# A change to a kernel

A Trainium2 kernel in Tile for eight cores. Each change is traced through the code before it is run; then its result is given, and at the end why.

## The inputs

From the reference program:

~~~python
kernel_name = 'mk_decoder_preln_d1_seqx_r2_f0b5b6'
~~~

The reference program's inputs, by name, type and shape, before any split over the cores:

~~~text
x: bfloat16 [2, 2048, 512]
ctx_1024: bfloat16 [2, 77, 512]
L0_attn_W_q: bfloat16 [512, 512]
L0_attn_W_k: bfloat16 [512, 512]
L0_attn_W_v: bfloat16 [512, 512]
L0_attn_W_o: bfloat16 [512, 512]
L0_ffn_weights: bfloat16 [512, 512]
L0_ffn_scale: bfloat16 [512]
L0_ffn_bias: bfloat16 [512]
~~~

## The kernel

This version passes the check below.

~~~python
import ml_dtypes
import numpy as np
import concourse.bass as bass
from concourse import mybir
B, S, D, H, DK, FC = 2, 2048, 512, 16, 32, 77
EPS = 1e-5
GELU_A = 0.044715
GELU_C = 1.5957691216057308
RC = 4.25
NPT = 18
NQ = 256
XCH = tuple((g, 0, 512) for g in range(4))
OWNER = {0: (0, 0), 1: (0, 256), 2: (1, 0), 3: (1, 256), 4: (2, 0), 5: (2, 256), 6: (3, 0), 7: (3, 256)}
LAST = len(XCH) - 1
BLOCKS = [(0, (0, 1)), (1, (0, 1)), (0, (2,)), (1, (2,)), (0, (3,)), (1, (3,)), (2, (0, 1, 2, 3)), (3, (0, 1, 2, 3))]
BLOCKS += [(c, (4, 5)) for c in range(4)] + [(c, (6, 7)) for c in range(4)] + [(c, tuple(range(8))) for c in range(4, 8)]
def input_shard_spec():
    heads = (("core_b", "hbm"), None)
    return {
        "x": ("core_a", None, None),
        "ctx_1024": ("core_a", None, None),
        "L0_attn_W_q": heads,
        "L0_attn_W_k": heads,
        "L0_attn_W_v": heads,
    }
def _tables():
    inv = 1.0 / 10000.0 ** (np.arange(0, DK, 2, dtype=np.float32) / DK)
    ang = np.arange(S, dtype=np.float32)[None, :] * inv[:, None].astype(np.float32)
    cos = np.repeat(np.cos(ang), 2, axis=0)
    sin = np.repeat(np.sin(ang), 2, axis=0)
    sin[0::2] *= -1.0
    t = np.stack([np.tile(cos, (4, 1)), np.tile(sin, (4, 1))], axis=1)
    t = t.reshape(128, 2, 4, 512).transpose(2, 0, 1, 3)
    return np.ascontiguousarray(t).astype(np.float16)
class Clock:
    LAT = 0.2
    def __init__(self):
        self.t = {"pe": 0.0, "act": 0.0, "dve": 0.0, "pool": 0.0}
        self.mode = None
    def op(self, eng, cost, ready=0.0):
        start = max(self.t[eng], ready + self.LAT)
        self.t[eng] = start + cost
        return self.t[eng]
    def pe(self, cols, mode, ready=0.0):
        start = max(self.t["pe"] + (0.11 if mode != self.mode else 0.0), ready + self.LAT)
        self.mode = mode
        self.t["pe"] = start + cols / 1950.0
        return self.t["pe"]
def kernel(tc, ins, outs):
    nc = tc.nc
    bf, f32, f16, i32 = mybir.dt.bfloat16, mybir.dt.float32, mybir.dt.float16, mybir.dt.int32
    AF, ALU, ET = mybir.ActivationFunctionType, mybir.AluOpType, mybir.EngineType
    x, ctx = ins["x"], ins["ctx_1024"]
    out = outs[0]
    group = [list(range(8))]
    ck = Clock()
    rope_d = nc.inline_tensor(_tables(), name="rope_tables")
    cst = np.zeros((128, 256), np.float32)
    cst[:, :128] = np.eye(128)
    cst[np.arange(128), 128 + (np.arange(128) ^ 1)] = 1.0
    cst_d = nc.inline_tensor(cst.astype(ml_dtypes.bfloat16), name="const_mats")
    pid_pe = nc.tensor.partition_id()
    pid_sp = nc.sync.partition_id()
    slot0 = nc.tensor.snap((pid_pe // 4) * 4)
    tok0 = nc.sync.snap((pid_sp % 4) * 128)
    with (
        tc.manual_schedule(engines={ET.PE, ET.Activation, ET.DVE, ET.Pool, ET.SP}),
        tc.sbuf_pool(name="const", bufs=1) as cp,
        tc.sbuf_pool(name="xin", bufs=2) as xp,
        tc.sbuf_pool(name="work", bufs=2) as wp,
        tc.sbuf_pool(name="once", bufs=1) as w1,
        tc.sbuf_pool(name="big", bufs=4) as bp,
        tc.sbuf_pool(name="od", bufs=4) as odp,
        tc.sbuf_pool(name="pt", bufs=NPT // 2) as pp,
        tc.psum_pool(name="ops", bufs=1) as ops,
        tc.psum_pool(name="mps", bufs=2) as mps,
    ):
        sps_pool = tc.psum_pool(name="sps", bufs=1)
        sps = sps_pool.__enter__()
        V_, A_, G_, T_ = nc.vector, nc.scalar, nc.gpsimd, nc.tensor
        xg = [bp.tile([128, 4, 512], bf, name="xg") for grp in range(4)]
        rope = [cp.tile([128, 2, 512], f16, name=f"rope{grp}") for grp in range(4)]
        cmat = cp.tile([128, 256], bf, name="cmat")
        ident, pswap = cmat[:, 0:128], cmat[:, 128:256]
        wraw = {nm: cp.tile([128, 512], bf, name=f"w{nm}") for nm in ("q", "k", "v")}
        A_.preload_act_table_set("natural_log_exp_and_others")
        def load_w(nm):
            nc.sync.dma_start(out=wraw[nm][:], in_=ins[f"L0_attn_W_{nm}"][:, :])
        for n in range(4):
            nc.sync.dma_start(out=xg[0][:, n, :], in_=x[0, n * 128 : (n + 1) * 128, :])
            if n == 0:
                nc.sync.dma_start(out=cmat[:], in_=cst_d[:, :])
        load_w("q")
        load_w("k")
        nc.sync.dma_start(out=rope[0][:], in_=rope_d[0])
        load_w("v")
        for grp in range(1, 4):
            nc.sync.dma_start(
                out=xg[grp][:],
                in_=x[0, grp * 512 : (grp + 1) * 512, :].rearrange("(n p) d -> p n d", p=128),
            )
            nc.sync.dma_start(out=rope[grp][:], in_=rope_d[grp])
        wo_raw = cp.tile([128, 4, 512], bf, name="wo_raw")
        nc.sync.dma_start(out=wo_raw[:], in_=ins["L0_attn_W_o"][:, :].rearrange("(n p) d -> p n d", p=128))
        wf_raw = cp.tile([128, 4, 512], bf, name="wf_raw")
        nc.sync.dma_start(out=wf_raw[:], in_=ins["L0_ffn_weights"][:, :].rearrange("(n p) d -> p n d", p=128))
        ctx_sb = cp.tile([FC, 512], bf, name="ctx_sb")
        nc.sync.dma_start(out=ctx_sb[:], in_=ctx[0, :, :])
        fscale = cp.tile([128, 4], bf, name="fscale")
        with nc.allow_non_contiguous_dma("small per-row scale"):
            nc.sync.dma_start(out=fscale[:], in_=ins["L0_ffn_scale"][:].rearrange("(n p) -> p n", p=128))
        biasb = cp.tile([128, 512], bf, name="biasb")
        nc.sync.dma_start(out=biasb[:], in_=ins["L0_ffn_bias"][:].unsqueeze(0).to_broadcast([128, 512]))
        xown = []
        for j, (grp, qo, nq) in enumerate(XCH):
            t = cp.tile([128, 512], bf, name=f"xown{j}")
            nc.sync.dma_start(out=t[:], in_=x[0, bass.ds(tok0 + grp * 512 + qo, 128), :])
            xown.append(t)
        dummy = cp.tile([128, 512], bf, name="dummy")
        V_.memset(dummy[:], 0.5)
        epsc = cp.tile([128, 1], f32, name="epsc")
        V_.memset(epsc[:], EPS)
        ones = cp.tile([128, 32], bf, name="ones")
        V_.memset(ones[:], 1.0)
        neghalf = cp.tile([128, 4], f32, name="neghalf")
        G_.memset(neghalf[:], -0.5)
        wtile = ops.tile([128, 2, NQ], f32, name="O")
        def warm(n):
            for _ in range(n):
                T_.matmul(wtile[:].rearrange("p a b -> p (a b)"), dummy[:, 0:128], dummy[:], start=True, stop=True)
        warm(8)
        xT = [cp.tile([128, 4, 512], bf, name=f"xT{grp}") for grp in range(4)]
        KT = [cp.tile([128, 512], bf, name=f"K{g}") for g in range(4)]
        QT = [cp.tile([128, 512], bf, name=f"Q{g}") for g in range(4)]
        V = [cp.tile([128, 4, 128], bf, name=f"V{grp}") for grp in range(4)]
        mv = [cp.tile([128, 4, 2], f32, name=f"mv{grp}") for grp in range(4)]
        nb = [cp.tile([128, 4], f32, name=f"nb{grp}") for grp in range(4)]
        rs = [cp.tile([128, 4], f32, name=f"rs{grp}") for grp in range(4)]
        def stats(grp, lo, hi):
            st = wp.tile([128, 2, 6], f32, name="st")
            for n in range(lo, hi):
                V_.bn_stats(st[:, n - lo, :], xg[grp][:, n, :])
            for n in range(lo, hi):
                V_.bn_aggr(mv[grp][:, n, :], st[:, n - lo, :])
        wT = {}
        def score_tile(three):
            return sps.tile([128, 3, 512], f32, name="s3") if three else sps.tile([128, 2, 512], f32, name="s2")
        def wtrans(nm):
            ps = score_tile(nm == "q")
            v = ps[:, 0:2, :].rearrange("p a b -> p (a b)").rearrange("p (d n) -> p d n", n=256)
            for dt in range(4):
                T_.matmul(v[:, dt, :], wraw[nm][:, dt * 128 : (dt + 1) * 128], cmat[:], start=True, stop=True)
            wT[nm] = cp.tile([128, 4, 256], bf, name=f"wT{nm}")
            return v, wT[nm]
        def ln_exp(grp, lo, hi):
            lv = wp.tile([128, 4], f32, name="lv")
            A_.activation(lv[:, lo:hi], mv[grp][:, lo:hi, 1], AF.Ln, bias=epsc[:, 0:1])
            A_.activation(rs[grp][:, lo:hi], lv[:, lo:hi], AF.Exp, scale=-0.5)
        xh = {}
        st23 = cp.tile([128, 2, 6], f32, name="st23")
        def normalise_x(eng, grp, n):
            t = wp.tile([128, 512], bf, name=f"xh{n % 2}")
            if eng is V_:
                V_.tensor_scalar(t[:], xg[grp][:, n, :], mv[grp][:, n, 0:1], rs[grp][:, n : n + 1], ALU.subtract, ALU.mult)
            else:
                G_.tensor_scalar(t[:], xg[grp][:, n, :], rs[grp][:, n : n + 1], nb[grp][:, n : n + 1], ALU.mult, ALU.add)
            xh[grp, n] = t
        def neg_mean_rstd(grp, lo, hi):
            G_.tensor_tensor(out=nb[grp][:, lo:hi], in0=mv[grp][:, lo:hi, 0], in1=rs[grp][:, lo:hi], op=ALU.mult)
            G_.tensor_scalar(nb[grp][:, lo:hi], nb[grp][:, lo:hi], -1.0, 0.0, ALU.mult, ALU.add)
        def group_rstd(grp, lo, hi):
            ve = wp.tile([128, 4], f32, name="ve")
            G_.tensor_scalar(ve[:, lo:hi], mv[grp][:, lo:hi, 1], 1.0, EPS, ALU.mult, ALU.add)
            G_.tensor_tensor(out=rs[grp][:, lo:hi], in0=ve[:, lo:hi], in1=neghalf[:, lo:hi], op=ALU.pow)
            neg_mean_rstd(grp, lo, hi)
        def rope_add(grp, t, dst, sl):
            r = wp.tile([128, 2, 256], bf, name="tt")
            V_.tensor_tensor(out=r[:], in0=t, in1=rope[grp][:, :, sl], op=ALU.mult)
            V_.tensor_tensor(out=dst[:, sl], in0=r[:, 0, :], in1=r[:, 1, :], op=ALU.add)
        def project(nm, t, grp, sl):
            for half in range(2):
                for dt in range(4):
                    T_.matmul(t[:, half, :], wT[nm][:, dt, half * 128 : half * 128 + 128], xT[grp][:, dt, sl], start=dt == 0, stop=dt == 3)
        def bank(t, i):
            return t[:, i, :].rearrange("p (a b) -> p a b", a=2)
        ha, hb = slice(0, 256), slice(256, 512)
        stats(0, 0, 2)
        ln_exp(0, 0, 2)
        psq, tq = wtrans("q")
        V_.bn_stats(st23[:, 0, :], xg[0][:, 2, :])
        normalise_x(V_, 0, 0)
        normalise_x(V_, 0, 1)
        A_.activation(tq[:], psq, AF.Copy)
        x01 = mps.tile([128, 2, 4, 128], bf, name="m")
        for n in range(2):
            for dt in range(4):
                T_.transpose(x01[:, n, dt, :], xh[0, n][:, dt * 128 : (dt + 1) * 128], ident)
        psk, tk = wtrans("k")
        A_.activation(tk[:], psk, AF.Copy)
        warm(3)
        V_.bn_stats(st23[:, 1, :], xg[0][:, 3, :])
        for n in range(2):
            V_.bn_aggr(mv[0][:, 2 + n, :], st23[:, n, :])
        group_rstd(0, 2, 4)
        for n in range(2):
            V_.tensor_copy(xT[0][:, :, n * 128 : (n + 1) * 128], x01[:, n, :, :])
        t2 = score_tile(True)
        t3 = score_tile(False)
        project("q", bank(t2, 0), 0, ha)
        normalise_x(V_, 0, 2)
        normalise_x(V_, 0, 3)
        rope_add(0, bank(t2, 0), QT[0], ha)
        project("k", bank(t3, 0), 0, ha)
        x23 = mps.tile([128, 2, 4, 128], bf, name="m")
        for n in range(2):
            for dt in range(4):
                T_.transpose(x23[:, n, dt, :], xh[0, 2 + n][:, dt * 128 : (dt + 1) * 128], ident)
        A_.activation(xT[0][:, :, 256:512].rearrange("p d (n t) -> p n d t", n=2), x23[:], AF.Copy)
        rope_add(0, bank(t3, 0), KT[0], ha)
        stats(1, 0, 2)
        group_rstd(1, 0, 2)
        ck.t.update(pe=0.0, act=0.0, dve=1.5, pool=1.5)
        k_ready = [0.0] + [1e9] * 7
        q_ready = [0.0] + [1e9] * 7
        v_ready = [1e9] * 8
        s_ready = [0.0, 0.0, 2.5] + [1e9] * 5
        psum = {"free": 0.0, "last": 0.0}
        def released(e):
            psum["free"], psum["last"] = psum["last"], e
            return e
        def evac(cost, e):
            return released(ck.op("dve", cost, e))
        def rotary_q(grp):
            p1 = mps.tile([128, 512], f32, name="m")
            for dt in range(4):
                if dt == 2:
                    yield 0.0, 1024, "hold"
                T_.matmul(p1[:], wT["q"][:, dt, 0:128], xT[grp][:, dt, :], start=dt == 0, stop=dt == 3)
                e = ck.pe(512, "f")
            ps = wp.tile([128, 512], bf, name="p1s")
            V_.tensor_copy(ps[:], p1[:])
            e = evac(0.65, e)
            t1 = wp.tile([128, 512], bf, name="t1")
            V_.tensor_tensor(out=t1[:], in0=ps[:], in1=rope[grp][:, 0, :], op=ALU.mult)
            ck.op("dve", 0.4)
            yield e, 512
            p2 = mps.tile([128, 512], f32, name="m")
            T_.matmul(p2[:], pswap, ps[:], start=True, stop=True)
            e = ck.pe(512, "f", e)
            t2 = wp.tile([128, 512], bf, name="t2")
            V_.tensor_tensor(out=t2[:], in0=p2[:], in1=rope[grp][:, 1, :], op=ALU.mult)
            e = evac(0.65, e)
            V_.tensor_tensor(out=QT[grp][:], in0=t1[:], in1=t2[:], op=ALU.add)
            e = ck.op("dve", 0.45)
            q_ready[2 * grp] = q_ready[2 * grp + 1] = e
        def v_half(hg):
            grp, o = hg // 2, 2 * (hg % 2)
            yield 0.0, 512
            ps = mps.tile([128, 2, 128], f32, name="m")
            for n in range(2):
                if n:
                    yield 0.0, 512, "hold"
                for dt in range(4):
                    T_.matmul(ps[:, n, :], xT[grp][:, dt, (o + n) * 128 : (o + n + 1) * 128], wT["v"][:, dt, :], start=dt == 0, stop=dt == 3)
                e = ck.pe(512, "f")
            V_.tensor_copy(V[grp][:, o : o + 2, :], ps[:])
            v_ready[hg] = evac(0.4, e)
        def rstd_of(hg):
            grp, o = hg // 2, 2 * (hg % 2)
            stats(grp, o, o + 2)
            group_rstd(grp, o, o + 2)
            s_ready[hg] = ck.op("pool", 1.3, ck.op("dve", 1.4))
        def normalised(hg, eng):
            grp, o = hg // 2, 2 * (hg % 2)
            for n in range(o, o + 2):
                normalise_x(eng, grp, n)
                e = ck.op("dve", 0.35, s_ready[hg]) if eng is V_ else ck.op("pool", 0.75, s_ready[hg])
            return e
        def turned(hg, e):
            grp, o = hg // 2, 2 * (hg % 2)
            yield e, 512
            ps = mps.tile([128, 4, 256], bf, name="m")
            for n in range(2):
                if n:
                    yield e, 512, "hold"
                for dt in range(4):
                    T_.transpose(ps[:, dt, n * 128 : (n + 1) * 128], xh[grp, o + n][:, dt * 128 : (dt + 1) * 128], ident)
                e2 = ck.pe(512, "f", e)
            V_.tensor_copy(xT[grp][:, :, o * 128 : o * 128 + 256], ps[:])
            x_ready[hg] = evac(0.65, e2)
        def rotated(nm, hg, pool):
            grp, o = hg // 2, 2 * (hg % 2)
            sl = slice(o * 128, o * 128 + 256)
            dst = KT[grp] if nm == "k" else QT[grp]
            if pool is mps:
                yield x_ready[hg], 1024
            else:
                yield x_ready[hg], 1024, "hold"
            pk = pool.tile([128, 2, 256], f32, name="m" if pool is mps else "O")
            for half in range(2):
                if half:
                    yield 0.0, 1024, "hold"
                for dt in range(4):
                    T_.matmul(pk[:, half, :], wT[nm][:, dt, half * 128 : half * 128 + 128], xT[grp][:, dt, sl], start=dt == 0, stop=dt == 3)
                e = ck.pe(1024, "f", x_ready[hg])
            rope_add(grp, pk[:], dst, sl)
            e = ck.op("dve", 0.65, e)
            if pool is mps:
                released(e)
            (k_ready if nm == "k" else q_ready)[hg] = ck.op("dve", 0.3)
        def keys(hg):
            yield from rotated("k", hg, mps)
        x_ready = [0.0] * 8
        def first_task():
            yield 0.3, 1024
            pk = mps.tile([128, 2, 256], f32, name="m")
            project("k", pk, 0, hb)
            e = ck.pe(2048, "f")
            rope_add(0, pk[:], KT[0], hb)
            evac(0.65, e)
            k_ready[1] = ck.op("dve", 0.3, e)
            e2 = normalised(2, G_)
            yield 0.3, 1024, "hold"
            pq = ops.tile([128, 2, NQ], f32, name="O")
            project("q", pq, 0, hb)
            e = ck.pe(2048, "f")
            rope_add(0, pq[:], QT[0], hb)
            q_ready[1] = ck.op("dve", 0.95, e)
            rstd_of(3)
            yield from turned(2, e2)
            n3 = normalised(3, G_)
            yield from rotated("k", 2, ops)
            yield from turned(3, n3)
            yield from rotated("k", 3, ops)
            rstd_of(4)
            yield from rotated("q", 2, mps)
            n4 = normalised(4, G_)
            yield from rotated("q", 3, ops)
            yield 0.0, 512
            ps = mps.tile([128, 4, 128], bf, name="m")
            for dt in range(4):
                T_.transpose(ps[:, dt, :], wraw["v"][:, dt * 128 : (dt + 1) * 128], ident)
            wT["v"] = cp.tile([128, 4, 128], bf, name="wTv")
            V_.tensor_copy(wT["v"][:], ps[:])
            e = evac(0.4, ck.pe(512, "f"))
            rstd_of(5)
            yield e, 0
            yield from v_half(0)
            yield from v_half(1)
            yield from turned(4, n4)
            n5 = normalised(5, G_)
            yield from v_half(2)
            yield from keys(4)
            rstd_of(6)
            yield from v_half(3)
            yield from turned(5, n5)
            n6 = normalised(6, G_)
            yield from v_half(4)
            yield from keys(5)
            rstd_of(7)
            yield from turned(6, n6)
            n7 = normalised(7, G_)
            yield from v_half(5)
            yield from keys(6)
            yield from turned(7, n7)
            yield from v_half(6)
            yield from keys(7)
            yield from v_half(7)
        def q_task(grp):
            yield 0.0, 1024
            yield from rotary_q(grp)
        late = {}
        def evac_t(dst, src, cols):
            V_.tensor_copy(dst, src)
            return evac(0.065 + cols * 0.52 / 1000, ck.t["pe"])
        def wo_task():
            woT = bp.tile([128, 4, 512], bf, name="xg")
            for g in range(4):
                yield 0.0, 512
                ps = mps.tile([128, 4, 128], bf, name="m")
                for m in range(4):
                    T_.transpose(ps[:, m, :], wo_raw[:, m, g * 128 : (g + 1) * 128], ident)
                ck.pe(512, "f")
                evac_t(woT[:, g, :], ps[:].rearrange("p a b -> p (a b)"), 512)
            late["woT"] = woT
        def wf_task():
            sg = bp.tile([128, 4, 512], bf, name="xg")
            sm = cp.tile([128, 4], f32, name="sgm")
            sst = cp.tile([128, 4, 6], f32, name="sst")
            smv = cp.tile([128, 4, 2], f32, name="smv")
            fs = cp.tile([128, 4], f32, name="fs32")
            V_.tensor_copy(fs[:], fscale[:])
            for n in range(4):
                G_.tensor_scalar(sg[:, n, :], wf_raw[:, n, :], 0.0, 2.0, ALU.is_ge, ALU.mult)
                e = ck.op("pool", 2.1)
                yield e, 0
            for n in range(4):
                V_.bn_stats(sst[:, n, :], sg[:, n, :])
                ck.op("dve", 0.65)
                yield ck.t["dve"], 0
            for n in range(4):
                V_.bn_aggr(smv[:, n, :], sst[:, n, :])
            V_.tensor_copy(sm[:], smv[:, :, 0])
            for n in range(4):
                V_.tensor_scalar(sg[:, n, :], sg[:, n, :], sm[:, n : n + 1], fs[:, n : n + 1], ALU.subtract, ALU.mult)
                e = ck.op("dve", 0.33)
                if n % 2:
                    yield ck.t["dve"], 0
            wfT = bp.tile([128, 4, 512], bf, name="xg")
            for dt in range(4):
                yield e, 512
                ps = mps.tile([128, 4, 128], bf, name="m")
                for n in range(4):
                    T_.transpose(ps[:, n, :], sg[:, n, dt * 128 : (dt + 1) * 128], ident)
                ck.pe(512, "f")
                evac_t(wfT[:, dt, :], ps[:].rearrange("p a b -> p (a b)"), 512)
            late["wfT"] = wfT
        def ctx_task():
            cm = cp.tile([FC, 1], f32, name="cm")
            cc = w1.tile([FC, 512], bf, name="cc")
            V_.tensor_reduce(out=cm[:], in_=ctx_sb[:], axis=mybir.AxisListType.X, op=ALU.add)
            V_.tensor_scalar(cm[:], cm[:], 1.0 / 512.0, None, ALU.mult)
            V_.tensor_scalar(cc[:], ctx_sb[:], cm[:, 0:1], None, ALU.subtract)
            yield ck.op("dve", 1.2), 512
            cT = cp.tile([128, 4, FC], bf, name="cT")
            ps = mps.tile([128, 4, 128], bf, name="m")
            for dt in range(4):
                T_.transpose(ps[:, dt, 0:FC], cc[:, dt * 128 : (dt + 1) * 128], ident[0:FC, 0:FC])
            ck.pe(512, "f")
            evac_t(cT[:], ps[:, :, 0:FC], 4 * FC)
            late["cT"] = cT
        fin = {}
        def tmp(shape, dt, final, name):
            return (fin["pool"] if final else mps).tile(shape, dt, name=name if final else "m")
        def row_rstd(src, n, final):
            st = (w1 if final else wp).tile([128, 6], f32, name="lst" + "f" * final)
            V_.bn_stats(st[:n], src)
            m = (w1 if final else wp).tile([128, 2], f32, name="lmv" + "f" * final)
            V_.bn_aggr(m[:n], st[:n])
            e = ck.op("dve", 0.75)
            r = (w1 if final else wp).tile([128, 1], f32, name="lrs" + "f" * final)
            ve = (w1 if final else wp).tile([128, 1], f32, name="lve" + "f" * final)
            G_.tensor_scalar(ve[:n], m[:n, 1:2], 1.0, EPS, ALU.mult, ALU.add)
            G_.tensor_tensor(out=r[:n], in0=ve[:n], in1=neghalf[:n, 0:1], op=ALU.pow)
            return r, ck.op("pool", 0.9, e)
        def transposed(src, n, final):
            ps = tmp([128, 4, 128], bf, final, "fxt")
            for dt in range(4):
                T_.transpose(ps[:, dt, :n], src[:n, dt * 128 : (dt + 1) * 128], ident[:n, :n])
            e = ck.pe(512, "f")
            xt = (w1 if final else wp).tile([128, 4, 128], bf, name="lxt" + "f" * final)
            if final:
                A_.activation(xt[:, :, :n], ps[:, :, :n], AF.Copy)
            else:
                V_.tensor_copy(xt[:, :, :n], ps[:, :, :n])
                e = evac(0.4, e)
            return xt, e
        def tail(j, rcv, ready, final):
            grp, qo, nq = XCH[j]
            n = nq // 4
            yield ready, 1024
            wo = tmp([128, 512], f32, final, "fwo")
            if final:
                T_.matmul(wo[:n], ident[:n, :n], xown[j][:], start=True, stop=False)
            for g in range(4):
                if g == 2 and not final:
                    yield 0.0, 1024, "hold"
                T_.matmul(wo[:n], rcv[:, bass.ds(slot0 + g, 1), :], late["woT"][:, g, :], start=g == 0 and not final, stop=g == 3)
                e = ck.pe(512, "f", ready)
            x1 = (w1 if final else wp).tile([128, 512], bf, name="x1" + "f" * final)
            if final:
                A_.activation(x1[:n], wo[:n], AF.Copy)
                r, er = row_rstd(wo[:n], n, final)
            else:
                V_.tensor_tensor(out=x1[:n], in0=wo[:n], in1=xown[j][:], op=ALU.add)
                e = evac(0.65, e)
                r, er = row_rstd(x1[:n], n, final)
            yield e, 512
            xt, e = transposed(x1, n, final)
            yield e, 400
            hp = tmp([128, FC], f32, final, "fsm")
            for dt in range(4):
                T_.matmul(hp[:n], xt[:, dt, :n], late["cT"][:, dt, :], start=dt == 0, stop=dt == 3)
            e = ck.pe(400, "f", e)
            g = (w1 if final else wp).tile([128, FC], bf, name="g" + "f" * final)
            if final or fin.get("gelu"):
                A_.activation(g[:n], hp[:n], AF.Gelu_apprx_tanh, scale=r[:n, 0:1])
                e = max(e, er) + 0.5
                released(e)
            else:
                h = wp.tile([128, FC], f32, name="h")
                V_.tensor_scalar(h[:n], hp[:n], r[:n, 0:1], None, ALU.mult)
                evac(0.15, max(e, er))
                u = wp.tile([128, FC], f32, name="u")
                V_.tensor_tensor(out=u[:n], in0=h[:n], in1=h[:n], op=ALU.mult)
                V_.scalar_tensor_tensor(out=u[:n], in0=u[:n], scalar=1.0 / GELU_A, in1=h[:n], op0=ALU.add, op1=ALU.mult)
                e = ck.op("dve", 0.5)
                while ck.t["act"] < e and not state.get("drain"):
                    yield max(e - 2.5, ck.t["pe"] + 0.15), 0
                A_.activation(u[:n], u[:n], AF.Exp, scale=-GELU_C * GELU_A)
                e = ck.op("act", 0.15, e)
                V_.tensor_scalar(u[:n], u[:n], 1.0, None, ALU.add)
                V_.reciprocal(u[:n], u[:n])
                V_.tensor_tensor(out=g[:n], in0=u[:n], in1=h[:n], op=ALU.mult)
                e = ck.op("dve", 1.0, e)
            if final:
                op = tmp([128, 512], f32, final, "fop")
                T_.matmul(op[:n], ident[:n, :n], x1[:n], start=True, stop=False)
            yield e, 128
            gp = tmp([128, 128], bf, final, "fsm")
            T_.transpose(gp[:FC, :n], g[:n], ident[:n, :n])
            gT = (w1 if final else wp).tile([128, 128], bf, name="gT" + "f" * final)
            V_.tensor_copy(gT[:FC, :n], gp[:FC, :n])
            e = evac(0.15, ck.pe(128, "f", e))
            yield e, 512
            if not final:
                op = tmp([128, 512], f32, final, "fop")
            T_.matmul(op[:n], gT[:FC, :n], ctx_sb[:], start=not final, stop=True)
            e = ck.pe(512, "f", e)
            x2 = (w1 if final else wp).tile([128, 512], bf, name="x2" + "f" * final)
            if final:
                A_.activation(x2[:n], op[:n], AF.Copy)
                r, er = row_rstd(op[:n], n, final)
            else:
                V_.tensor_tensor(out=x2[:n], in0=op[:n], in1=x1[:n], op=ALU.add)
                e = evac(0.65, e)
                r, er = row_rstd(x2[:n], n, final)
            yield e, 512
            xt, e = transposed(x2, n, final)
            yield e, 1024
            parts_ = 2 if final else 1
            w = 512 // parts_
            for part in range(parts_):
                cs = slice(part * w, part * w + w)
                yp = tmp([128, 512], f32, final, ("fwo", "fxt")[part] if final else "m")
                for dt in range(4):
                    if dt == 2 and not final:
                        yield 0.0, 1024, "hold"
                    T_.matmul(yp[:n, :w], xt[:, dt, :n], late["wfT"][:, dt, cs], start=dt == 0, stop=dt == 3)
                    e = ck.pe(w, "f", e)
                y = (w1 if final else wp).tile([128, 512], bf, name="y" + "f" * final)
                V_.scalar_tensor_tensor(out=y[:n, :w], in0=yp[:n, :w], scalar=r[:n, 0:1], in1=biasb[:n, cs], op0=ALU.mult, op1=ALU.add)
                evac(0.65, max(e, er))
                V_.tensor_scalar(y[:n, :w], y[:n, :w], 100.0, -100.0, ALU.min, ALU.max)
                yo = xp.tile([128, w], bf, name=f"yo{w}")
                V_.tensor_tensor(out=yo[:], in0=x2[:n, cs], in1=y[:n, :w], op=ALU.add)
                ck.op("dve", 0.6)
                if final:
                    ev = bp.tile([128, 8, 256], bf, name="xg")
                else:
                    ev = w1.tile([128, 8, 512], bf, name="ev")
                with tc.collective(replica_groups=group, shared_outs=[ev[:]], sems=1) as cc:
                    cc.remote_dma_broadcast_einops(ev[:], yo[:], remote_sem=cc.sems[0], repeat="R p f -> S p R f")
                    cc.wait_inc(cc.sems[0], 16, acquire=[ev[:]])
                t0 = grp * 512 + qo
                for b in range(2):
                    nc.sync.dma_start(out=out[b, t0 : t0 + nq, cs].rearrange("(r p) f -> p r f", p=n), in_=ev[:, 4 * b : 4 * b + 4, :])
        def warm_tail(k):
            if "warm" not in fin:
                fin["warm"] = fin["pool"].tile([128, 512], f32, name="fwarm")
            for _ in range(k):
                T_.matmul(fin["warm"][:], dummy[:, 0:128], dummy[:], start=True, stop=True)
        def pool_reciprocal(o, e):
            z = odp.tile([128, NQ], f32, name="rz")
            t = w1.tile([128, NQ], f32, name="rt")
            V_.tensor_scalar(z[:].bitcast(i32), o.bitcast(i32), 0x7FFFFFFF, None, ALU.bitwise_xor)
            e = ck.op("dve", 0.33, e)
            mul = lambda a, b, c: G_.tensor_tensor(out=a, in0=b, in1=c, op=ALU.mult)
            mul(t[:], o, z[:])
            G_.tensor_scalar(t[:], t[:], 1.0, -2.0 * RC, ALU.mult, ALU.add)
            mul(z[:], z[:], t[:])
            mul(t[:], o, z[:])
            G_.tensor_scalar(t[:], t[:], 1.0, 2.0 * RC * RC, ALU.mult, ALU.add)
            mul(z[:], z[:], t[:])
            return z, ck.op("pool", 3.5, e)
        snd = {}
        def normalise(c, o, e):
            X, off = OWNER[c]
            key, n = X, 128
            if X == LAST:
                key, off, n = c, 0, 64
            if key not in snd:
                snd[key] = xp.tile([128, 8, n], bf, name=f"snd{n}")
            dst = [snd[key][:, lo + off // n : lo + (off + NQ) // n, :].rearrange("p a b -> p (a b)") for lo in (0, 4)]
            if c < 7 and c != 5:
                w, e = pool_reciprocal(o[:, 1, :], e)
                G_.tensor_tensor(out=w[:], in0=o[:, 0, :], in1=w[:], op=ALU.mult)
                for d in dst:
                    G_.tensor_scalar(d, w[:], -1.0 / RC**4, 0.0, ALU.mult, ALU.add)
                e = ck.op("pool", 1.5, e)
            else:
                r = w1.tile([128, NQ], f32, name="rcp")
                if c < 7:
                    V_.reciprocal(r[:], o[:, 1, :])
                    e = ck.op("dve", 1.7, e)
                else:
                    lr = w1.tile([128, NQ], f32, name="lr")
                    A_.activation(lr[:], o[:, 1, :], AF.Ln)
                    A_.activation(r[:], lr[:], AF.Exp, scale=-1.0)
                    e = ck.op("act", 0.75, e)
                    A_.preload_act_table_set("gelu_apprx_tanh_and_others")
                    fin["gelu"] = True
                V_.tensor_tensor(out=dst[0], in0=o[:, 0, :], in1=r[:], op=ALU.mult)
                V_.tensor_copy(dst[1], dst[0])
                e = ck.op("dve", 0.55, e)
            return e
        rcvs = {}
        def exchange(X, c, e):
            if X not in rcvs:
                rcvs[X] = xp.tile([128, 8, 128], bf, name="rcv")
            src, dst = snd[X if X < LAST else c], rcvs[X][:]
            if X == LAST:
                dst = rcvs[X][:, :, (c - 6) * 64 : (c - 5) * 64]
            with tc.collective(replica_groups=group, shared_outs=[dst], sems=1) as cc:
                cc.remote_dma_broadcast_einops(dst, src[:], remote_sem=cc.sems[0], rearrange="R p S f -> S p R f")
                cc.wait_inc(cc.sems[0], 16, acquire=[dst])
            if left[X] == 0:
                tasks.append(tail(X, rcvs[X], e + 2.5, X == LAST))
        tasks = [first_task(), q_task(2), wo_task(), ctx_task(), wf_task(), q_task(3)]
        Ptile, exp_end = {}, {}
        avq = []
        state = {"O": None, "o_free": 0.0, "width": 1}
        od, begun = {}, set()
        left = {X: sum(len(k) for c, k in BLOCKS if OWNER[c][0] == X) for X in range(len(XCH))}
        parts = {c: sum(1 for d, _ in BLOCKS if d == c) for c, _ in BLOCKS}
        active = []
        def heads():
            while len(active) < state["width"] and tasks:
                advance([tasks.pop(0), None], new=True)
            held = [a for a in active if len(a[1]) > 2]
            return held or active
        def advance(a, new=False):
            try:
                a[1] = next(a[0])
                if new:
                    active.append(a)
            except StopIteration:
                if not new:
                    active.remove(a)
        def ready_at(a):
            w = a[1]
            return w[0] if len(w) > 2 or w[1] == 0 else max(w[0], psum["free"])
        def av_ready(c, kp, first, last):
            e = max(exp_end[c, kp], v_ready[kp])
            return max(e, state["o_free"]) if first else e
        def emit_av():
            c, kp, first, last = avq.pop(0)
            e = av_ready(c, kp, first, last)
            X, off = OWNER[c]
            if first:
                state["O"] = ops.tile([128, 2, NQ], f32, name="O")
            O = state["O"]
            kg = kp // 2
            for which in range(2):
                for f in range(2):
                    kn = 2 * (kp % 2) + f
                    for h in range(4):
                        lhsT = V[kg][:, kn, 32 * h : 32 * h + 32] if which == 0 else ones[:]
                        T_.matmul(
                            O[32 * h : 32 * h + 32, which, :], lhsT, Ptile[c, kp, h][:, f, :],
                            start=first and f == 0 and which == 0, stop=last and f == 1, tile_position=(0, 32 * h), skip_group_check=True,
                        )
                    e2 = ck.pe(NQ, "c", e)
            if not last:
                left[X] -= 1
                return
            left[X] -= 1
            if c == 7:
                exchange(X, c, normalise(c, O, e2))
                return
            if c not in od:
                od[c] = odp.tile([128, 2, NQ], f32, name="od")
            if c in begun:
                V_.tensor_tensor(out=od[c][:], in0=O[:], in1=od[c][:], op=ALU.add)
            else:
                V_.tensor_copy(od[c][:], O[:])
            begun.add(c)
            state["o_free"] = e2 = ck.op("dve", 0.65, e2)
            parts[c] -= 1
            if parts[c] == 0:
                e2 = normalise(c, od[c], e2)
            if left[X] == 0 or c == 6 and parts[c] == 0:
                exchange(X, c, e2)
        def fill(limit, u1):
            kind = None
            while True:
                now = ck.t["pe"]
                if now >= limit:
                    return
                hs = heads()
                slack = SLACK
                fit = [a for a in hs if ready_at(a) + ck.LAT <= now + 0.05 and now + a[1][1] / 1950.0 + 0.1 <= limit + slack]
                av_ok = avq and av_ready(*avq[0]) + ck.LAT <= now + 0.05 and now + 0.64 <= limit + slack
                if kind == "av" and len(avq) <= 7:
                    fit = [a for a in fit if a[1][1] == 0 or len(a[1]) > 2]
                if kind == "f" and len(avq) <= 7:
                    av_ok = False
                if av_ok and len(avq) > (2 if u1 > 225 or any(v[3] and v[0] >= 5 for v in avq) else 5):
                    emit_av()
                    kind = "av"
                elif fit:
                    kind = "f" if fit[0][1][1] else kind
                    advance(fit[0])
                elif av_ok:
                    kind = "av"
                    emit_av()
                else:
                    nxt = [ready_at(a) for a in hs] + ([av_ready(*avq[0])] if avq else [])
                    nxt = [v for v in nxt if now < v + ck.LAT < limit]
                    if not nxt:
                        return
                    ck.t["pe"] = min(nxt) + ck.LAT
        SLACK = 0.6
        hist = []
        units = []
        for c, kps in BLOCKS:
            for kp in kps:
                for h in range(4):
                    units.append((c, kp, h, kp == kps[0], kp == kps[-1]))
        u1, nbatch = 0, 0
        while u1 < len(units):
            u0, size = u1, 2 if nbatch % 2 else 3
            u1, nbatch = u0 + size, nbatch + 1
            state["width"] = 2 if u0 >= 100 else 1
            batch = units[u0:u1]
            while True:
                need = max(max(k_ready[kp], q_ready[c]) for c, kp, _, _, _ in batch)
                now = ck.t["pe"]
                if need <= now + 0.3:
                    break
                hs = heads()
                if hs and ready_at(hs[0]) <= now + 0.05 and (need > 1e8 or now + hs[0][1][1] / 1950.0 <= need + 0.3):
                    advance(hs[0])
                elif avq and av_ready(*avq[0]) <= now and now + 0.65 <= need:
                    emit_av()
                else:
                    ck.t["pe"] = min([need] + [ready_at(a) for a in hs[:1] if ready_at(a) > now + 0.05])
            nb_ = len(batch)
            s = score_tile(size == 3)
            sv = s[:].rearrange("p b (f n) -> p b f n", f=2)
            for f in range(2):
                for i, (c, kp, h, _, _) in enumerate(batch):
                    kn = 2 * (kp % 2) + f
                    q = QT[c // 2][32 * h : 32 * h + 32, :]
                    q = q[:, NQ * (c % 2) : NQ * (c % 2) + NQ] if c < 6 else q.rearrange("k (r g p) -> k g r p", g=2, p=64)[:, c - 6]
                    T_.matmul(
                        sv[:, i, f, :], KT[kp // 2][32 * h : 32 * h + 32, kn * 128 : (kn + 1) * 128], q,
                        start=True, stop=True, tile_position=(32 * h, 0),
                    )
            e = ck.pe(2 * NQ, "r", hist[-2] if len(hist) > 1 else 0.0)
            pt = pp.tile([128, size, 2, NQ], bf, name=f"pt_{size}")
            A_.activation(pt[:, :nb_], sv[:, :nb_], AF.Exp, scale=DK ** -0.5)
            e = ck.op("act", 0.051 + 0.4267 * nb_, e)
            hist.append(e)
            for i, (c, kp, h, first, last) in enumerate(batch):
                Ptile[c, kp, h] = pt[:, i]
                if h == 3:
                    exp_end[c, kp] = e
                    avq.append((c, kp, first, last))
            while len(avq) > (NPT * 5) // 8 - 3:
                if v_ready[avq[0][1]] > 1e8:
                    advance(heads()[0])
                else:
                    emit_av()
            if u1 >= len(units):
                break
            fill(hist[-2] + ck.LAT if len(hist) > 1 else ck.t["pe"], u1)
        state["drain"], state["width"] = True, 3
        sps_pool.__exit__(None, None, None)
        fin_pool = tc.psum_pool(name="fps", bufs=1)
        fin["pool"] = fin_pool.__enter__()
        while avq or heads():
            now = ck.t["pe"]
            hs = heads()
            nxt = min(hs, key=ready_at) if hs else None
            for a in hs:
                if a[0].gi_frame.f_locals.get("final") and ready_at(a) <= max(now, ready_at(nxt)) + 0.3 and len(nxt[1]) == 2:
                    nxt = a
            if avq and (not hs or av_ready(*avq[0]) <= max(now, ready_at(nxt))) and not (hs and len(nxt[1]) > 2):
                emit_av()
            elif len(nxt[1]) > 2 or ready_at(nxt) <= now + 0.6:
                advance(nxt)
            else:
                warm_tail(1)
                ck.t["pe"] += 0.27
        fin_pool.__exit__(None, None, None)
~~~

## The check

Each version is built for the chip and then run in the instruction-level simulator with its race detector on. The run must end, and the outputs must be finite and agree with the reference within bounds. A version can fail by a data race, a semaphore race, a deadlock, NaN or inf, wrong values, a read of memory that it has not written, or a refusal by the build. The simulator fills memory that was never written with NaN and refuses most reads of bytes that still belong to an earlier tile. Tile gives a tile its slot at its first write; tiles of one tag take their slots in the order in which the code first writes them, while other ready work may be reordered; a deadlock over slots is found when the kernel is built.

## Change 1, to the kernel above

~~~diff
--- before.py
+++ after.py
@@ -6,6 +6,7 @@
 EPS = 1e-5
 GELU_A = 0.044715
 GELU_C = 1.5957691216057308
+BOUND = 400.0
 RC = 4.25
 NPT = 18
 NQ = 256
@@ -124,6 +125,14 @@
         V_.memset(ones[:], 1.0)
         neghalf = cp.tile([128, 4], f32, name="neghalf")
         G_.memset(neghalf[:], -0.5)
+        blk = cp.tile([128, 4], bf, name="blk")
+        G_.memset(blk[:], 0.0)
+        for h in range(4):
+            G_.memset(blk[32 * h : 32 * h + 32, h : h + 1], 1.0)
+        square = cp.tile([128, 128], bf, name="square")
+        G_.memset(square[:], 1.0)
+        slow = cp.tile([128, S], bf, name="slow")
+        G_.memset(slow[:], 0.0)
         wtile = ops.tile([128, 2, NQ], f32, name="O")
         def warm(n):
             for _ in range(n):
@@ -363,12 +372,94 @@
             yield from v_half(5)
             yield from keys(6)
             yield from turned(7, n7)
+            norms(0)
+            norms(1)
             yield from v_half(6)
             yield from keys(7)
             yield from v_half(7)
         def q_task(grp):
             yield 0.0, 1024
             yield from rotary_q(grp)
+        guard = {}
+        pending = []
+        def norms(grp):
+            t = [w1.tile([128, 512], bf, name=f"sq{i}") for i in range(2)]
+            G_.tensor_tensor(out=t[0][:], in0=KT[grp][:], in1=KT[grp][:], op=ALU.mult)
+            G_.tensor_tensor(out=t[1][:], in0=QT[grp][:], in1=QT[grp][:], op=ALU.mult)
+            if grp == 0:
+                guard["sq"] = cp.tile([128, 512], bf, name="sqm")
+                G_.tensor_tensor(out=guard["sq"][:], in0=t[0][:], in1=t[1][:], op=ALU.add)
+            else:
+                G_.tensor_tensor(out=t[0][:], in0=t[0][:], in1=t[1][:], op=ALU.add)
+                V_.tensor_tensor(out=guard["sq"][:], in0=guard["sq"][:], in1=t[0][:], op=ALU.max)
+            return ck.op("dve", 0.4, ck.op("pool", 3.4, max(k_ready[2 * grp + 1], q_ready[2 * grp + 1])))
+        def guard_task():
+            for grp in (2, 3):
+                yield max(k_ready[2 * grp + 1], q_ready[2 * grp + 1]), 0
+                e = norms(grp)
+            yield e, 512
+            ps = mps.tile([128, 16], f32, name="m")
+            for n in range(4):
+                T_.matmul(ps[:, 4 * n : 4 * n + 4], guard["sq"][:, n * 128 : (n + 1) * 128], blk[:], start=True, stop=True)
+            e = ck.pe(512, "f", e)
+            mx = cp.tile([128, 1], f32, name="gmx")
+            V_.tensor_reduce(out=mx[:], in_=ps[:], axis=mybir.AxisListType.X, op=ALU.max)
+            over = cp.tile([128, 1], bf, name="gover")
+            V_.tensor_scalar(over[:], mx[:], BOUND, None, ALU.is_gt)
+            e = evac(0.3, e)
+            yield e, 128
+            ps = mps.tile([128, 1], f32, name="m")
+            T_.matmul(ps[:], square[:], over[:], start=True, stop=True)
+            e = ck.pe(128, "f", e)
+            unsafe = cp.tile([128, 1], i32, name="unsafe")
+            V_.tensor_scalar(unsafe[:], ps[:], 0.5, None, ALU.is_gt)
+            cnt = cp.tile([128, 1], f32, name="gcnt")
+            V_.tensor_copy(cnt[:], ps[:])
+            mask = cp.tile([128, NQ], mybir.dt.uint16, name="gmask")
+            V_.tensor_scalar(mask[:], dummy[:, 0:NQ], cnt[:, 0:1], None, ALU.is_le)
+            guard["mask"] = mask
+            e = evac(0.5, e)
+            yield e + 3.0, 0
+            rv = nc.values_load(unsafe[0:1, 0:1], min_val=0, max_val=1)
+            yield e + 5.0, 0
+            with tc.If(rv > 0):
+                exact_attention()
+            guard["done"] = True
+        def exact_attention():
+            P, PT = [t[:].rearrange("p a b -> p (a b)") for t in xT[0:2]]
+            for h in range(4):
+                rows = slice(32 * h, 32 * h + 32)
+                for qt in range(16):
+                    sc = [score_tile(True), score_tile(False)]
+                    parts = [(sc[0][:].rearrange("p a b -> p (a b)"), P[:, 0:1536]), (sc[1][:, 0, :], P[:, 1536:2048])]
+                    for g in range(4):
+                        T_.matmul(
+                            sc[g // 3][:, g % 3, :], QT[qt // 4][rows, (qt % 4) * 128 : (qt % 4) * 128 + 128], KT[g][rows, :],
+                            start=True, stop=True, tile_position=(32 * h, 0),
+                        )
+                    m = wp.tile([128, 8], f32, name="em")
+                    for i, (src, _) in enumerate(parts):
+                        V_.tensor_reduce(out=m[:, i : i + 1], in_=src, axis=mybir.AxisListType.X, op=ALU.max)
+                    V_.tensor_tensor(out=m[:, 2:3], in0=m[:, 0:1], in1=m[:, 1:2], op=ALU.max)
+                    V_.tensor_scalar(m[:, 3:4], m[:, 2:3], -(DK ** -0.5), None, ALU.mult)
+                    for i, (src, dst) in enumerate(parts):
+                        A_.activation(dst, src, AF.Exp, scale=DK ** -0.5, bias=m[:, 3:4], accum_out=m[:, 4 + i : 5 + i])
+                    V_.tensor_tensor(out=m[:, 6:7], in0=m[:, 4:5], in1=m[:, 5:6], op=ALU.add)
+                    V_.reciprocal(m[:, 7:8], m[:, 6:7])
+                    V_.tensor_scalar(P, P, m[:, 7:8], None, ALU.mult)
+                    for half in range(2):
+                        ps = mps.tile([128, 1024], bf, name="m")
+                        for k in range(8):
+                            kt = 8 * half + k
+                            T_.transpose(ps[:, k * 128 : (k + 1) * 128], P[:, kt * 128 : (kt + 1) * 128], ident)
+                        V_.tensor_copy(PT[:, half * 1024 : half * 1024 + 1024], ps[:])
+                    o = mps.tile([128, 128], f32, name="m")
+                    for kt in range(16):
+                        T_.matmul(
+                            o[rows, :], V[kt // 4][:, kt % 4, rows], PT[:, kt * 128 : (kt + 1) * 128],
+                            start=kt == 0, stop=kt == 15, tile_position=(0, 32 * h), skip_group_check=True,
+                        )
+                    V_.tensor_copy(slow[rows, qt * 128 : (qt + 1) * 128], o[rows, :])
         late = {}
         def evac_t(dst, src, cols):
             V_.tensor_copy(dst, src)
@@ -579,15 +670,20 @@
             key, n = X, 128
             if X == LAST:
                 key, off, n = c, 0, 64
+            exact = slow[:, c * NQ : c * NQ + NQ]
+            if c > 5:
+                exact = slow[:, 1536:2048].rearrange("k (r g p) -> k g r p", g=2, p=64)[:, c - 6]
             if key not in snd:
                 snd[key] = xp.tile([128, 8, n], bf, name=f"snd{n}")
             dst = [snd[key][:, lo + off // n : lo + (off + NQ) // n, :].rearrange("p a b -> p (a b)") for lo in (0, 4)]
             if c < 7 and c != 5:
                 w, e = pool_reciprocal(o[:, 1, :], e)
                 G_.tensor_tensor(out=w[:], in0=o[:, 0, :], in1=w[:], op=ALU.mult)
-                for d in dst:
-                    G_.tensor_scalar(d, w[:], -1.0 / RC**4, 0.0, ALU.mult, ALU.add)
-                e = ck.op("pool", 1.5, e)
+                G_.tensor_scalar(dst[0], w[:], -1.0 / RC**4, 0.0, ALU.mult, ALU.add)
+                e = ck.op("pool", 1.1, e)
+                V_.copy_predicated(dst[0], guard["mask"][:], exact)
+                G_.tensor_copy(dst[1], dst[0])
+                e = ck.op("pool", 0.4, ck.op("dve", 0.3, e))
             else:
                 r = w1.tile([128, NQ], f32, name="rcp")
                 if c < 7:
@@ -601,6 +697,7 @@
                     A_.preload_act_table_set("gelu_apprx_tanh_and_others")
                     fin["gelu"] = True
                 V_.tensor_tensor(out=dst[0], in0=o[:, 0, :], in1=r[:], op=ALU.mult)
+                V_.copy_predicated(dst[0], guard["mask"][:], exact)
                 V_.tensor_copy(dst[1], dst[0])
                 e = ck.op("dve", 0.55, e)
             return e
@@ -614,9 +711,9 @@
             with tc.collective(replica_groups=group, shared_outs=[dst], sems=1) as cc:
                 cc.remote_dma_broadcast_einops(dst, src[:], remote_sem=cc.sems[0], rearrange="R p S f -> S p R f")
                 cc.wait_inc(cc.sems[0], 16, acquire=[dst])
-            if left[X] == 0:
+            if c != 6:
                 tasks.append(tail(X, rcvs[X], e + 2.5, X == LAST))
-        tasks = [first_task(), q_task(2), wo_task(), ctx_task(), wf_task(), q_task(3)]
+        tasks = [first_task(), q_task(2), q_task(3), guard_task(), wo_task(), ctx_task(), wf_task()]
         Ptile, exp_end = {}, {}
         avq = []
         state = {"O": None, "o_free": 0.0, "width": 1}
@@ -678,9 +775,15 @@
             state["o_free"] = e2 = ck.op("dve", 0.65, e2)
             parts[c] -= 1
             if parts[c] == 0:
-                e2 = normalise(c, od[c], e2)
-            if left[X] == 0 or c == 6 and parts[c] == 0:
-                exchange(X, c, e2)
+                pending.append((c, e2))
+                finish_chunks()
+        def finish_chunks():
+            while pending and "done" in guard:
+                c, e = pending.pop(0)
+                e = normalise(c, od[c], e)
+                X = OWNER[c][0]
+                if c in (1, 3, 5, 6):
+                    exchange(X, c, e)
         def fill(limit, u1):
             kind = None
             while True:
@@ -762,6 +865,7 @@
                     advance(heads()[0])
                 else:
                     emit_av()
+            finish_chunks()
             if u1 >= len(units):
                 break
             fill(hist[-2] + ck.LAT if len(hist) > 1 else ck.t["pe"], u1)
~~~

### Trace

1. Hunks, in order.
 - `BOUND = 400.0` is added.
 - Const tiles `blk`, `square` and `slow` (4 KiB per partition) are added, all filled by GpSimd memsets.
 - `norms(0)` and `norms(1)` are called inside `first_task`.
 - `norms`, `guard_task` and `exact_attention` are added. They use tags `sq0`, `sq1`, `sqm`, `gmx`, `gover`, `unsafe`, `gcnt`, `gmask` and `em`; PSUM tags `m`, `s3` and `s2`; and `xT[0:2]` as scratch.
 - `normalise` gains `copy_predicated` from `slow` under `guard["mask"]`.
 - `exchange` appends a tail when `c != 6`.
 - `tasks` is reordered, with the guard fourth.
 - `emit_av` defers to `pending` and `finish_chunks`. One `finish_chunks()` call is added to the batch loop.

2. Space. The new SBUF is about 4096 + 3·1024 + 512 + 264 bytes plus small tiles, near 8 KiB. The existing pools are dominated by `pt` (9·3072 + 9·2048 = 46 KiB), `xg` (16 KiB) and `xT` (16 KiB), far from 208 KiB. PSUM has no new tag: `ops` 1 + `mps` 2 + `sps` 3 + 2 = 8 banks. The `[128, 1024]` bf16 tile is 2048 bytes, one bank. Closed.

3. First writers. `blk` is zeroed, then four blocks at partitions 0, 32, 64 and 96 are set. `slow` is fully zeroed, so an untaken If leaves it readable. `guard["sq"]` is written by `norms(0)` before `norms(1)` reads it. When these run, `first_task` has already called `rotated("k", 2..3)` and `rotated("q", 2..3)`, so KT and QT of groups 0 and 1 are written. Closed.

4. GpSimd operands. `norms` multiplies SBUF tiles only. The PSUM reads of `guard_task` (`tensor_reduce` of `ps`, the `tensor_scalar` into `unsafe`, the copy to `cnt`) are on VectorE. The Trainium skill's PSUM page bars GpSimd from PSUM, and no added line breaks that. Closed.

5. Mask values. `square` all ones times `over` gives the count of partitions over the bound in every partition. `dummy` is 0.5, and `is_le` against `cnt` gives 0 for a count of 0 and 1 for a count of at least 1. That is the right polarity.

6. Exact path. P takes 1536 + 512 columns from `s3` and bank 0 of `s2`. `g // 3, g % 3` gives (0,0), (0,1), (0,2), (1,0), which agrees. The last head has `rows` 96..127 and `tile_position=(96, 0)` for scores, (0, 96) for the output. By the time the guard gets that far, group 0 and 1 projections and `v_half(0..3)` have been issued from `first_task`, so reuse of `xT[0:2]` destroys nothing still wanted. Closed.

7. Does the task queue let the guard observe readiness? `guard_task` does `yield max(k_ready[2 * grp + 1], q_ready[2 * grp + 1]), 0`. The tuple is evaluated once and stored in `a[1]`; `ready_at` returns `w[0]` for a zero-cost entry. If `q_ready[7]` is still 1e9 when that expression runs, the guard remains ready at 1e9 even after `q_task(3)` sets it.

8. Unit counts. Six early blocks give 32 units, blocks 2 and 3 give 32 (64), chunks 0..3 with (4, 5) give 32 (96), with (6, 7) another 32 (128), and chunks 4..7 give 128 (256). Batches of 3 and 2 put a batch at u0 = 100, which needs `k_ready[7]`; from there `state["width"]` is 2. `first_task` charges about 35,000 columns, 18 us, against roughly 14 us of free PE time plus deferred AV work before unit 100, so it ends near that point.

9. Order after unit 100. Active is [first, q2], then [q2, q3]; when q2 ends, `heads` pops the guard: [q3, guard]. The guard's first value is finite, since q2 set `q_ready[5]`. q3, as far as it has not done so while q2 was waiting, must still make two 1024 slices, wait for its 0.65 us evacuation, then do the 512 piece; only then is `q_ready[7]` set.

10. Can the guard move in between? In `fill`, after an AV, `fit = [a for a in fit if a[1][1] == 0 or len(a[1]) > 2]` drops q3's entries of cost 1024 or 512 and keeps the guard's zero-cost entry. While q3 waits for its evacuation, the guard is also the only fit. Either way `advance` runs `norms(2)` and stores (1e9, 0). Escape needs q3 to finish before any such slot, or before width 2 while the queue is still serial. The clock estimate is coarse, so this is likely rather than certain.

11. Consequence. A stuck guard never writes `guard["mask"]` or `guard["done"]`. Chunks 0..6 stay in `pending`. In the drain, `emit_av` for chunk 7 calls `normalise(c, O, e2)` directly, without testing `done`, and `guard["mask"][:]` is a missing key. Tracing stops at build time. Adding AV work does not refresh the tuple, and the drain takes the AV because `av_ready` is below 1e9.

12. If the guard does finish: its If is issued before chunk 7, and `finish_chunks` after each batch empties `pending` in order 0, 1, 2 and so on. Exchanges at 1, 3, 5 and 6 match `OWNER` pairs. For group 3, `c == 7` alone appends the tail while `c != 6` blocks the earlier one. Closed.

13. Shapes in `copy_predicated`. For c ≤ 5 all three operands are [128, 256]. For c = 6 and 7, `exact` is `slow[:, 1536:2048].rearrange(...)[:, c - 6]`, shape [128, 4, 64], while `dst[0]` and the mask are [128, 256]. Counts agree at 256 per partition and the token order r, p matches QT's. Other elementwise operations rearrange to equal shapes first; only `matmul` is shown taking a [.., 4, 64] operand against 256. Whether the builder of `copy_predicated` accepts it is not shown, so this is a second open risk at build time.

14. Predicated operands. All three start at partition 0 in SBUF, so the quadrant hang described on the Trainium skill's VectorE page does not arise. The mask is uint16 beside bf16 data. In the branch `c < 7 and c != 5` the write of `dst[0]` follows a GpSimd write and precedes a GpSimd copy; Tile's tracking orders both. Closed.

15. Weighing. Data flow, space and the exact path close. Two build-time risks remain: the stale 1e9 readiness that leaves chunk 7 without `guard["mask"]`, ranked first, and the unequal shapes for chunks 6 and 7. Neither yields a race or wrong numbers. The forecast is a stop in the build, with a pass if q3 happens to finish before the guard's second yield and the shapes are accepted.

Verdict before the run: the build refuses it (chance of passing: 38 in 100).

### Result

The version deadlocked.

~~~text
concourse.bass_interp.DeadlockException: Deadlock detected!
Tile m_6392 (needed by I-6393, InstMatmult from kernel.py::574) is waiting for a slot of tag 'm' (without tag= or offset=, a tile's tag is its name) of pool 'mps' (bufs=2); all of that tag's slots are held by m_6370, m_6385.
Tile x1_6375 (needed by I-6376, InstTensorTensor from kernel.py::566) is waiting for a slot of tag 'x1' (without tag= or offset=, a tile's tag is its name) of pool 'work' (bufs=2); all of that tag's slots are held by x1_5657, x1_6236.
If the tiles on a line above must be live at the same time, raise bufs= for their tag or give some of them another tag.
Core 0, ins I-6378, InstBNStats from kernel.py::528 deadlocked waiting for instruction I-6376, InstTensorTensor from kernel.py::566 to complete in instruction I-6378
Core 0, ins I-6380, InstBNStatsAggregate from kernel.py::530 deadlocked waiting for instruction I-6378, InstBNStats from kernel.py::528 to complete in instruction I-6380
Core 0, ins I-6383, InstTensorScalarPtr from kernel.py::534 deadlocked waiting for instruction I-6380, InstBNStatsAggregate from kernel.py::530 to complete in instruction I-6383
Core 0, ins I-6384, InstTensorTensor from kernel.py::535 deadlocked waiting for instruction I-6383, InstTensorScalarPtr from kernel.py::534 to complete in instruction I-6384
Core 0, ins I-6388, InstTensorCopy from kernel.py::604 deadlocked waiting for instruction I-6380, InstBNStatsAggregate from kernel.py::530 to start in instruction I-6388
Core 0, ins I-6394, InstMatmult from kernel.py::574 deadlocked waiting for instruction I-6393, InstMatmult from kernel.py::574 to start in instruction I-6394
Core 0, ins I-6395, InstMatmult from kernel.py::574 deadlocked waiting for instruction I-6394, InstMatmult from kernel.py::574 to start in instruction I-6395
Core 0, ins I-6398, InstActivation from kernel.py::578 deadlocked waiting for instruction I-6396, InstMatmult from kernel.py::574 to complete in instruction I-6398
[cut]
~~~

## Trying a fix

Tile x1_6375 finds both `x1` slots of pool `work` held by x1_5657 and x1_6236. Line 566 is the add that first writes `x1` in a non-final tail. A tail keeps `x1` until its add into `x2`, several yields later. The drain admits three tasks, so tails 0, 1 and 2 can be live together. VectorE stops at I-6376, while the `x2` adds that free a slot stand behind it. The `m` wait at line 574 follows likely from that stop. The deferral through `pending` and `finish_chunks`, with the tails queued behind the guard, set it off. The message is cut. Each tail needs its own slots. `x2`, `lxt`, `lrs`, `g`, `gT`, `h` and `u` also cross yields, so they get per-tail names too, keeping the traced order.

~~~diff
--- before.py
+++ after.py
@@ -524,5 +524,5 @@
         def tmp(shape, dt, final, name):
             return (fin["pool"] if final else mps).tile(shape, dt, name=name if final else "m")
-        def row_rstd(src, n, final):
+        def row_rstd(src, n, final, j):
             st = (w1 if final else wp).tile([128, 6], f32, name="lst" + "f" * final)
             V_.bn_stats(st[:n], src)
@@ -530,15 +530,15 @@
             V_.bn_aggr(m[:n], st[:n])
             e = ck.op("dve", 0.75)
-            r = (w1 if final else wp).tile([128, 1], f32, name="lrs" + "f" * final)
+            r = w1.tile([128, 1], f32, name=f"lrs{j}")
             ve = (w1 if final else wp).tile([128, 1], f32, name="lve" + "f" * final)
             G_.tensor_scalar(ve[:n], m[:n, 1:2], 1.0, EPS, ALU.mult, ALU.add)
             G_.tensor_tensor(out=r[:n], in0=ve[:n], in1=neghalf[:n, 0:1], op=ALU.pow)
             return r, ck.op("pool", 0.9, e)
-        def transposed(src, n, final):
+        def transposed(src, n, final, j):
             ps = tmp([128, 4, 128], bf, final, "fxt")
             for dt in range(4):
                 T_.transpose(ps[:, dt, :n], src[:n, dt * 128 : (dt + 1) * 128], ident[:n, :n])
             e = ck.pe(512, "f")
-            xt = (w1 if final else wp).tile([128, 4, 128], bf, name="lxt" + "f" * final)
+            xt = w1.tile([128, 4, 128], bf, name=f"lxt{j}")
             if final:
                 A_.activation(xt[:, :, :n], ps[:, :, :n], AF.Copy)
@@ -559,14 +559,14 @@
                 T_.matmul(wo[:n], rcv[:, bass.ds(slot0 + g, 1), :], late["woT"][:, g, :], start=g == 0 and not final, stop=g == 3)
                 e = ck.pe(512, "f", ready)
-            x1 = (w1 if final else wp).tile([128, 512], bf, name="x1" + "f" * final)
+            x1 = w1.tile([128, 512], bf, name=f"x1_{j}")
             if final:
                 A_.activation(x1[:n], wo[:n], AF.Copy)
-                r, er = row_rstd(wo[:n], n, final)
+                r, er = row_rstd(wo[:n], n, final, j)
             else:
                 V_.tensor_tensor(out=x1[:n], in0=wo[:n], in1=xown[j][:], op=ALU.add)
                 e = evac(0.65, e)
-                r, er = row_rstd(x1[:n], n, final)
+                r, er = row_rstd(x1[:n], n, final, j)
             yield e, 512
-            xt, e = transposed(x1, n, final)
+            xt, e = transposed(x1, n, final, j)
             yield e, 400
             hp = tmp([128, FC], f32, final, "fsm")
@@ -574,5 +574,5 @@
                 T_.matmul(hp[:n], xt[:, dt, :n], late["cT"][:, dt, :], start=dt == 0, stop=dt == 3)
             e = ck.pe(400, "f", e)
-            g = (w1 if final else wp).tile([128, FC], bf, name="g" + "f" * final)
+            g = w1.tile([128, FC], bf, name=f"g{j}")
             if final or fin.get("gelu"):
                 A_.activation(g[:n], hp[:n], AF.Gelu_apprx_tanh, scale=r[:n, 0:1])
@@ -580,8 +580,8 @@
                 released(e)
             else:
-                h = wp.tile([128, FC], f32, name="h")
+                h = w1.tile([128, FC], f32, name=f"h{j}")
                 V_.tensor_scalar(h[:n], hp[:n], r[:n, 0:1], None, ALU.mult)
                 evac(0.15, max(e, er))
-                u = wp.tile([128, FC], f32, name="u")
+                u = w1.tile([128, FC], f32, name=f"u{j}")
                 V_.tensor_tensor(out=u[:n], in0=h[:n], in1=h[:n], op=ALU.mult)
                 V_.scalar_tensor_tensor(out=u[:n], in0=u[:n], scalar=1.0 / GELU_A, in1=h[:n], op0=ALU.add, op1=ALU.mult)
@@ -601,5 +601,5 @@
             gp = tmp([128, 128], bf, final, "fsm")
             T_.transpose(gp[:FC, :n], g[:n], ident[:n, :n])
-            gT = (w1 if final else wp).tile([128, 128], bf, name="gT" + "f" * final)
+            gT = w1.tile([128, 128], bf, name=f"gT{j}")
             V_.tensor_copy(gT[:FC, :n], gp[:FC, :n])
             e = evac(0.15, ck.pe(128, "f", e))
@@ -609,14 +609,14 @@
             T_.matmul(op[:n], gT[:FC, :n], ctx_sb[:], start=not final, stop=True)
             e = ck.pe(512, "f", e)
-            x2 = (w1 if final else wp).tile([128, 512], bf, name="x2" + "f" * final)
+            x2 = w1.tile([128, 512], bf, name=f"x2_{j}")
             if final:
                 A_.activation(x2[:n], op[:n], AF.Copy)
-                r, er = row_rstd(op[:n], n, final)
+                r, er = row_rstd(op[:n], n, final, j)
             else:
                 V_.tensor_tensor(out=x2[:n], in0=op[:n], in1=x1[:n], op=ALU.add)
                 e = evac(0.65, e)
-                r, er = row_rstd(x2[:n], n, final)
+                r, er = row_rstd(x2[:n], n, final, j)
             yield e, 512
-            xt, e = transposed(x2, n, final)
+            xt, e = transposed(x2, n, final, j)
             yield e, 1024
             parts_ = 2 if final else 1
~~~

No tail waits for another tail's tile any more. Within one tail, `lxt` and `lrs` are reused only after readers that the code issues earlier, so one slot each suffices. Three single sets replace two slots per tag, about 4.5 KiB more per partition on an estimated 195 KiB, below 208 KiB. Issue order stays as it was. The chief risk is a fault later in the drain that the deadlock hid, or wrong values from the guard. Chance of passing: 77 in 100.

The patched version passed the check.

The run confirms that the deadlock is gone; the patched version was not run on a chip. The patch cures the fault for the check, keeps the change and the drain's overlap, and gives up SBUF. The forecast's "about 4.5 KiB more" is at most about 4.1 KiB, and less where a tail takes the Gelu activation and makes no `h` or `u`. Its "No tail waits for another tail's tile any more" is too wide: tails still share `m`, `lst`, `y` and `ev`. Not every renamed tag is proven needed. The drain's width of 3 was another place.

## Why change 1 failed

The deciding rule is Tile's, and the message shows it: a slot is taken at a tile's first write and freed after its last access. On a manually ordered engine, a first write must not wait for an access that the code issues later on that engine. The passing kernel had the drain's width of 3 too; there each exchange ran as soon as its chunks ended, which likely staggered the tails.

On a chip. The build stops while the instructions are being ordered, so no program exists and nothing reaches a chip.

The trace in hindsight. The forecast of a stop in the build rested first on steps 7 to 11, and no step visited the drain's `state["drain"], state["width"] = True, 3`. Step 12 checked that the exchanges pair up and closed without counting tails alive together. Step 2 counted banks and bytes, never slots over time. Its "far from 208 KiB" is also wrong: it summed only the largest tags, while the tiles of all pools together come to about 195 KiB, and `pt` is 45 KiB, not 46. The two slots of `wp` and the tiles that each tail carries across several yields are all printed.

Steps 9 to 11 made the stale 1e9 tuple likely and predicted a missing `guard["mask"]`. The build got past that: I-6398 is the Gelu activation of a non-final tail, which follows chunk 7's `normalise`. Step 10 also left out that its filter applies only when `len(avq) <= 7`, and it wrongly let the filter drop both 1024 slices of q3: the second is a "hold" entry, which the filter keeps and which makes `heads` hide the guard. The patched version keeps the same `guard_task` lines, and it passes.

Step 13's open shape question is answered by the same fact: tracing went past `copy_predicated` for chunk 7, and the patched version keeps it. Step 15 ranked only those two risks.

To carry over. When a change delays work that spawns generator tasks, count how many of them the scheduler's width lets run at once and compare that with `bufs` of every tag a task holds across a yield, above all when the releasing instruction comes later on the same in-order engine.
